# A change to a kernel

A Trainium2 kernel in raw Bass. Each change is traced through the code before it is run; then its result is given, and at the end why.

## The inputs

From the reference program:

~~~python
kernel_name = 'mk_gnn_resnorm_d2_gnn_r32_5ad928'
~~~

The reference program's inputs, by name, type and shape:

~~~text
x: float32 [3125, 256]
src: int32 [50000]
dst: int32 [50000]
L0_gnn_W1: float32 [256, 256]
L0_gnn_b1: float32 [256]
L0_gnn_W2: float32 [256, 256]
L0_gnn_b2: float32 [256]
L0_gnn_W3: float32 [256, 256]
L0_gnn_b3: float32 [256]
L1_gnn_W_self: float32 [256, 256]
L1_gnn_W_neigh: float32 [256, 256]
~~~

## The kernel

This version passes the check below. Parts that the changes do not touch are left out, as marked.

~~~python
import numpy as np
import concourse.bass as bass
from concourse import mybir
from concourse.alu_op_type import AluOpType as ALU
F32 = mybir.dt.float32
F16 = mybir.dt.float16
I32 = mybir.dt.int32
ACT = mybir.ActivationFunctionType
N = 3125
E = 50000
D = 256
TR = 125
NT = N // TR
HB = D // 128
WIN = 20
NW = -(-N // WIN)
AC = NW * WIN
GE = 256
NG = -(-E // GE)
GK = -(-NG // 128)
GL = NG - 128 * (GK - 1)
ELAST = E - GE * (NG - 1)
NS = NW + NG - 1
AHEAD = 3
RING = AHEAD + 1
NSP = NS + RING
UNROLL = 8
assert NS % UNROLL == 0 and E % 128 < 256 and GK == 2
NOWHERE = 40000
ROUND = 1.5 * 2 ** 23
CT = 4
CW = CT * TR
NC = 1 + (NT - 1) // CT
TOPK = 32
GONE = -3.0e38
def chunk(i):
    if isinstance(i, int) and i < 2:
        return (1, CT) if i == 0 else (0, 1)
    return CT * i - (CT - 1), CT
def first_of(i):
    if isinstance(i, int) and i < 2:
        return CT * i
    return CT * i - (CT - 1)
def gnn(nc, x, src, dst, w1, b1, w2, b2, w3, b3, wself, wneigh, out):
    def sb(name, shape, dt):
        return nc.alloc_sbuf_tensor(name, shape, dt).ap()
    def sem(name):
        return nc.alloc_semaphore(name)
    xparts_dram = [nc.dram_tensor(f"xparts{l}", (NT, TR, 2 * D), F16, kind="Internal").ap() for l in range(3)]
    base_dram = nc.dram_tensor("base", (NT, TR, D), F32, kind="Internal").ap()
    AT = sb("AT", [128, NT * AC], F16)
    X = sb("X", [128, NT * 2 * D], F16)
    S = sb("S", [128, 14 * D], F32)
    W = sb("W", [128, HB, 2 * D], F32)
    W3 = sb("W3", [128, HB, D], F32)
    DG = sb("DG", [128, CT * TR], F32)
    B12 = sb("B12", [128, 2, D], F32)
    B3 = sb("B3", [128, D], F32)
    ident = sb("ident", [128, 128], F32)
    ident16 = sb("ident16", [128, TR], F16)
    zero16 = sb("zero16", [128, TR], F16)
    one16 = sb("one16", [128, 1], F16)
    one32 = sb("one32", [128, 1], F32)
    tabs = sb("tabs", [128, 8, NT], F32)
    deg, dinv, sdeg, rdeg, rneigh = (tabs[0:TR, i, :] for i in range(5))
    mhalf = tabs[0:TR, 5, :]
    phalf = tabs[0:TR, 6, :]
    steps_off = sb("steps_off", [1, NS], I32)
    stats = sb("stats", [128, CT, 6], F32)
    mv = sb("mv", [128, CT, 2], F32)
    rstd = sb("rstd", [128, CT], F32)
    top8 = sb("top8", [128, TOPK // 8, 8], F32)
    ATt = AT.rearrange("p (t c) -> p t c", t=NT)
    Xt = X.rearrange("p (t a d) -> p t a d", t=NT, a=2)
    St = S.rearrange("p (k d) -> p k d", d=D)
# ... lines 76 to 89 left out
    KEYS = NT * WIN
# ... lines 91 to 119 left out
    P = nc.alloc_psum_tensor("P", [128, 8, 512], F32).ap()
# ... lines 121 to 124 left out
    s_dc = sem("dve_constants_ready")
    s_v = sem("dve_step_done")
    s_p = sem("pool_step_done")
    s_zero = sem("at_zeroed")
# ... lines 129 to 136 left out
    s_diag = sem("self_loops_added")
# ... lines 138 to 146 left out
    s_aev = sem("chunk_evacuated")
# ... lines 148 to 155 left out
    s_used = sem("operand_tiles_used")
# ... lines 157 to 163 left out
    s_tc = sem("x1_transpose_copied")
    s_hh = sem("self_and_neighbour_ready")
    s_hn = sem("neighbour_copied")
    s_bs = sem("base_ready")
    s_bst = [sem(f"base_stored{i}") for i in range(2)]
    s_sp = sem("sparse_ready")
    s_wn = sem("neighbour_weights_loaded")
    s_nd = sem("self_loops_removed")
    s_topk = sem("topk_step_done")
    s_out = [sem(f"out_stored{i}") for i in range(2)]
    def edge_rows(a, k):
        n = 128 if k == 0 else GL - 1
        return a[128 * k * GE:(128 * k + n) * GE].rearrange("(g e) -> g e", e=GE), n
    def parts_rows(l, t0, nt):
        return xparts_dram[l][bass.ds(t0, nt), :, :].rearrange("t p e -> p t e")
    def tile_rows(a, t0, nt):
        return a[bass.ds(t0, nt), :, :].rearrange("t p d -> p t d")
# ... lines 181 to 185 left out
    NXG = -(-NT // 4)
    def chunks(eng, step):
        for i in range(3):
            step(i, i)
        with eng.Fori(0, (NC - 3) // 2) as turn:
            step(2 * turn + 3, 3)
            step(2 * turn + 4, 4)
    def slot2(k, j):
        return (first_of(k) + j) % 2
    def ring_slots(k, nt):
        return St[0:TR, 4 * (k % 2):4 * (k % 2) + nt, :]
    def ring_tile(k, j):
        return St[0:TR, 4 * (k % 2) + j, :]
    last_parts = [St[0:TR, 8 + r, :].bitcast(F16).rearrange("p (a d) -> p a d", a=2) for r in range(2)]
    neigh_row = St[0:TR, 10, :]
    neigh_left = St[0:TR, 11, :]
    sparse_row = St[0:TR, 12, :]
    x1T = [DG[:, r * 2 * TR:(r + 1) * 2 * TR].rearrange("p (h n) -> p h n", h=2) for r in range(2)]
    def agg_bank(li, h):
        return P[:, 2 * (li % 2) + h, :]
    with nc.Block() as block:
        @block.sync
        def _(sp):
            for q, a in ((0, src), (1, dst)):
                rows, n = edge_rows(a, 0)
                sp.dma_start(ints[0:n, q, 0, :], rows).then_inc(s_edges, 16)
            sp.wait_ge(s_dc, 1)
            for q, a in ((0, src), (1, dst)):
                rows, n = edge_rows(a, 1)
# ... lines 215 to 224 left out
            for a, dest in ((b1, B12[:, 0, :]), (b2, B12[:, 1, :]), (b3, B3[:, :])):
                sp.dma_start(dest, a.rearrange("(o d) -> o d", o=1).broadcast_to([128, D])).then_inc(s_wts, 16)
            sp.wait_ge(s_add, NS + 1)
            for g in range(NXG):
                nt = min(4, NT - 4 * g)
                if g >= 2:
                    sp.wait_ge(s_x1, 4 * (g - 1))
                sp.dma_start(St[0:TR, 4 * (g % 2):4 * (g % 2) + nt, :],
                             tile_rows(x_t, 4 * g, nt)).then_inc(s_xl[g % 2], 16)
            def reload(l):
                for q in range(NC):
                    t0, nt = (0, 1) if q == 0 else (4 * q - 3, CT)
                    i = {0: 1, 1: 0}.get(q, q)
                    if l < 2:
                        sp.wait_ge(s_st, 16 * (NC * l + max(i + 1, 2 if q < 2 else 0)))
                    else:
                        done = first_of(i) + nt
                        sp.wait_ge(s_st3[0], 16 * ((done + 1) // 2))
                        sp.wait_ge(s_st3[1], 16 * (done // 2))
                    sp.wait_ge(s_used, NC * NC * l + NC * (NC - 1) + q + 1)
                    sp.dma_start(Xt[0:TR, t0:t0 + nt, :, :].rearrange("p t a d -> p t (a d)"),
                                 parts_rows(l, t0, nt)).then_inc(s_re[q], 16)
            for l in range(2):
                for i in range(NC):
                    t0, nt = chunk(i)
                    sp.wait_ge(s_ph, NT * l + first_of(i) + nt)
                    sp.wait_ge(s_pl, NT * l + first_of(i) + nt)
                    sp.dma_start(parts_rows(l, t0, nt),
                                 parts_out[0:TR, 0:nt, :, :].rearrange("p j a d -> p j (a d)")).then_inc(s_st, 16)
                    if l == 0 and i == NC - 1:
                        sp.wait_ge(s_wx, NC)
                        for a, dest in ((wself, W[:, :, 0:D]), (wneigh, W[:, :, D:2 * D])):
                            sp.dma_start(dest, a.rearrange("(h p) d -> p h d", p=128)).then_inc(s_wn, 16)
                reload(l)
            def load_ring(i, rows):
                t0, nt = chunk(i)
                sp.dma_start(ring_slots(i, nt), tile_rows(rows, t0, nt)).then_inc(s_xr[i % 2], 16)
            sp.wait_ge(s_wx, 2 * NC)
            load_ring(0, x_t)
            load_ring(1, x_t)
            for i in range(NC):
                t0, nt = chunk(i)
                for j in range(nt):
                    o = first_of(i) + j
                    sp.wait_ge(s_bs, o + 1)
                    sp.dma_start(tile_rows(base_dram, t0 + j, 1), ring_slots(i, nt)[:, j:j + 1, :]
                                 ).then_inc(s_bst[i % 2], 16)
                    sp.wait_ge(s_ph, 2 * NT + o + 1)
                    sp.wait_ge(s_pl, 2 * NT + o + 1)
                    sp.dma_start(parts_rows(2, t0 + j, 1), last_parts[o % 2].rearrange("p a d -> p (a d)")
                                 .unsqueeze(1)).then_inc(s_st3[o % 2], 16)
                if i + 2 < NC:
                    sp.wait_ge(s_bst[i % 2], 16 * sum(chunk(c)[1] for c in range(i % 2, i + 1, 2)))
                    load_ring(i + 2, x_t)
            reload(2)
            for r in range(2):
                sp.wait_ge(s_bst[r], 16 * sum(chunk(c)[1] for c in range(r, NC, 2)))
            load_ring(0, base_dram)
            load_ring(1, base_dram)
            for i in range(NC):
                t0, nt = chunk(i)
                sp.wait_ge(s_ln, NT + first_of(i) + nt)
                sp.dma_start(tile_rows(out_t, t0, nt), ring_slots(i, nt)).then_inc(s_out[i % 2], 16)
                if i + 2 < NC:
# ... lines 289 to 293 left out
        def _(pool):
            done = [0]
            def link(ins):
                done[0] += 1
                ins.then_inc(s_p, 1)
                pool.wait_ge(s_p, done[0])
            link(pool.memset(ident[:, :], 0.0))
            link(pool.affine_select(out=ident[:, :], in_=ident[:, :], compare_op=ALU.not_equal, fill=1.0,
                                    base=0, pattern=[[-1, 128]], channel_multiplier=1))
            link(pool.iota(iota_s, pattern=[[1, NS]], base=0, channel_multiplier=0,
                           allow_small_or_imprecise_dtypes=True))
            link(pool.iota(gidx, pattern=[[128, 2]], base=0, channel_multiplier=1,
                           allow_small_or_imprecise_dtypes=True))
            link(pool.iota(iota_key, pattern=[[1, KEYS]], base=1, channel_multiplier=0,
                           allow_small_or_imprecise_dtypes=True))
            pool.iota(iota_lo, pattern=[[1, 128]], base=0, channel_multiplier=0,
                      allow_small_or_imprecise_dtypes=True).then_inc(s_pc, 1)
            half = NT * AC // 4
            pool.memset(AT[:, 0:2 * half].bitcast(F32), 0.0).then_inc(s_zero, 1)
            pool.wait_ge(s_tab, 1)
            pool.sem_inc(s_lo, 1)
            with pool.Fori(0, NS // UNROLL) as turn:
                s = turn * UNROLL
                pool.wait_ge(s_lo, s + 1)
                pool.nop(nofuse=True)
                pool.tensor_copy(turn_lo, steptab[:, 1, :, bass.ds(s, UNROLL)]).then_inc(s_turn, 1)
                pool.wait_ge(s_turn, turn + 1)
                for u in range(UNROLL):
                    pool.wait_ge(s_key, s + u + 1)
                    pool.nop(nofuse=True)
                    for h in range(2):
                        last = pool.tensor_scalar(lohot[:, u % RING, h, 0:TR], iota_lo[:, 0:TR],
                                                  turn_lo[:, h, u:u + 1], None, ALU.is_equal)
                    last.then_inc(s_lo, 1)
            pool.wait_ge(s_degc, 1)
            link(pool.tensor_tensor(dinv, deg, mhalf, ALU.pow))
            pool.tensor_tensor(sdeg, deg, phalf, ALU.pow).then_inc(s_pow, 1)
            def finish_rstd(k, li, nt):
                pool.wait_ge(s_mv, li + 1)
                pool.nop(nofuse=True)
                pool.tensor_scalar(rstd[0:TR, 0:nt], mv[0:TR, 0:nt, 1], 1e-5, None, ALU.add).then_inc(s_p, 1)
                pool.wait_ge(s_p, done[0] + 1 + li)
                pool.tensor_tensor(rstd[0:TR, 0:nt], rstd[0:TR, 0:nt], mhalf[:, 0:nt], ALU.pow).then_inc(s_rs, 1)
            def layer3(i, k):
                t0, nt = chunk(i)
                if k == 0:
                    pool.wait_ge(s_wts, 16 * 6)
                pool.wait_ge(s_xr[k % 2], 8 * (i + 2 - k % 2))
                pool.tensor_tensor(ring_slots(k, nt), ring_slots(k, nt),
                                   B3[0:TR, :].unsqueeze(1).broadcast_to([TR, nt, D]), ALU.add).then_inc(s_xb, 1)
                finish_rstd(k, i, nt)
                for j in range(nt):
                    o = first_of(i) + j
                    pool.wait_ge(s_ph, 2 * NT + o + 1)
                    pool.tensor_tensor(last_parts[slot2(k, j)][:, 1, :], sparse_row,
                                       last_parts[slot2(k, j)][:, 0, :], ALU.subtract).then_inc(s_pl, 1)
            chunks(pool, layer3)
            def layer4(i, k):
                finish_rstd(k, NC + i, chunk(i)[1])
            chunks(pool, layer4)
        @block.scalar
        def _(act):
            with act.Fori(0, NS // UNROLL) as turn:
                s = turn * UNROLL
                for u in range(UNROLL):
                    act.wait_ge(s_cnt, s + u + 1)
                    act.activation(counted[0:TR, u % RING, :], P[0:TR, u % RING, 0:KEYS], ACT.Copy).then_inc(s_cp, 1)
            for c in range(NXG):
                n = min(CW, N - CW * c)
                act.wait_ge(s_drow, c + 1)
                act.activation(S[0:1, 8 * D + 512 * (c % 2):8 * D + 512 * (c % 2) + n], P[0:1, c % 2, 0:n],
                               ACT.Copy).then_inc(s_dcp, 1)
            act.wait_ge(s_rd, 1)
            for t in range(NT):
                act.wait_ge(s_xl[t // 4 % 2], 16 * (t // 8 + 1))
                act.activation(Xt[0:TR, t, 0, :], St[0:TR, t % 8, :], ACT.Copy,
                               scale=dinv[:, t:t + 1]).then_inc(s_xh, 1)
            def high_parts(i, k, l):
                t0, nt = chunk(i)
                act.wait_ge(s_wx, NC * l + i + 1)
                if l or k:
                    act.wait_ge(s_st, 16 * (NC * l + i))
                for j in range(nt):
                    act.activation(parts_out[0:TR, j, 0, :], P[0:TR, 6 + j // 2, (j % 2) * D:(j % 2 + 1) * D],
                                   ACT.Copy, scale=rdeg[:, bass.ds(t0 + j, 1)]).then_inc(s_ph, 1)
            def layer1(i, k):
                t0, nt = chunk(i)
                act.wait_ge(s_used, NC * (i + 1))
                if k:
                    act.wait_ge(s_w1, i)
                act.activation(aggT[:, :, 0:nt * TR], P[:, 2 * (k % 2):2 * (k % 2) + 2, 0:nt * TR],
                               ACT.Copy).then_inc(s_aev, 1)
                high_parts(i, k, 0)
            chunks(act, layer1)
            chunks(act, lambda i, k: high_parts(i, k, 1))
            def layer3(i, k):
                nt = chunk(i)[1]
                def copy_transposed(j):
                    o = first_of(i) + j
                    act.wait_ge(s_tr, o + 1)
                    act.activation(x1T[slot2(k, j)], P[:, 4 + slot2(k, j), 0:2 * TR]
                                   .rearrange("p (h n) -> p h n", h=2), ACT.Copy).then_inc(s_tc, 1)
                copy_transposed(0)
                for j in range(nt):
                    o = first_of(i) + j
                    act.wait_ge(s_bs, o + 1)
                    if k or j:
                        act.wait_ge(s_sp, o)
                    act.activation(neigh_row, P[0:TR, 6 + slot2(k, j), D:2 * D], ACT.Copy).then_inc(s_hn, 1)
                    if j + 1 < nt:
                        copy_transposed(j + 1)
                    act.wait_ge(s_sp, o + 1)
                    if k >= 3:
                        act.wait_ge(s_st3[slot2(k, j)], 8 * (o - slot2(k, j)))
                    elif o >= 2:
                        act.wait_ge(s_st3[o % 2], 16 * (o // 2))
                    act.activation(last_parts[slot2(k, j)][:, 0, :], sparse_row, ACT.Copy).then_inc(s_ph, 1)
            chunks(act, layer3)
        @block.vector
        def _(dve):
            done = [0]
            def link(ins):
                done[0] += 1
                ins.then_inc(s_v, 1)
                dve.wait_ge(s_v, done[0])
            dve.memset(ints[0:GL, 0, 1, :], 0)
            link(dve.memset(ints[0:GL, 1, 1, :], NOWHERE))
            dve.memset(lastd[0:1, 0:1], 0)
            dve.memset(mhalf, -0.5)
            dve.memset(phalf, 0.5)
            dve.memset(zero16[:, :], 0.0)
            dve.memset(one16[:, :], 1.0)
            dve.memset(one32[:, :], 1.0).then_inc(s_dc, 1)
            quarter = NT * AC // 4
            dve.memset(steptab[:, :, :, NS:NSP], 0.0)
            dve.memset(AT[:, 2 * quarter:4 * quarter].bitcast(F32), 0.0).then_inc(s_zero, 1)
            dve.wait_ge(s_edges, 16 * 6)
            dve.wait_ge(s_prev, 32)
            dve.wait_ge(s_pc, 1)
            srcf, dstf = flts[:, 0, :, :], flts[:, 1, :, :]
            for k, n in ((0, 128), (1, GL)):
                dve.tensor_copy(srcf[0:n, k, :], ints[0:n, 0, k, :])
# ... lines 436 to 454 left out
                link(dve.scalar_tensor_tensor(gprev[0:n, k:k + 1], gprev[0:n, k:k + 1], -1.0,
                                              gidx[0:n, k:k + 1], ALU.add, ALU.add))
                link(dve.tensor_scalar(tmpk[0:n, :], iota_s[0:n, :], gprev[0:n, k:k + 1], None, ALU.is_gt))
                link(dve.scalar_tensor_tensor(grouphot[0:n, k, :], iota_s[0:n, :], gend[0:n, k:k + 1],
                                              tmpk[0:n, :], ALU.is_le, ALU.mult))
                dve.tensor_scalar(gcol16[0:n, k, :], iota_s[0:n, 0:128], 0.0, gidx[0:n, k:k + 1],
                                  ALU.mult, ALU.add).then_inc(s_v, 1)
                done[0] += 1
            dve.tensor_copy(ident16[:, :], ident[:, 0:TR]).then_inc(s_diag, 1)
            dve.wait_ge(s_sel, 1)
            link(dve.scalar_tensor_tensor(bstep, P[:, 6, 0:NS], -1.0, iota_s, ALU.mult, ALU.add))
            link(dve.tensor_scalar(steps_off[0:1, :], bstep[0:1, :], float(WIN), None, ALU.mult))
            for h in range(2):
                link(dve.tensor_tensor(tmpk, bstep, P[:, 4 + h, 0:NS], ALU.is_equal))
                link(dve.scalar_tensor_tensor(steptab[:, 0, h, 0:NS], P[:, h, 0:NS], 1.0, tmpk,
# ... lines 470 to 472 left out
            def keyhots(s, slot):
                for h in range(2):
                    last = dve.tensor_scalar(keyhot[:, slot, h, :], iota_key,
                                             steptab[:, 0, h, bass.ds(s, 1)], None, ALU.is_equal)
                last.then_inc(s_key, 1)
            for s in range(AHEAD):
                keyhots(s, s)
            dve.wait_ge(s_zero, 2)
            dve.sem_inc(s_add, 1)
            with dve.Fori(0, NS // UNROLL) as turn:
# ... lines 483 to 487 left out
                for u in range(UNROLL):
                    keyhots(s + u + AHEAD, (u + AHEAD) % RING)
                    dve.wait_ge(s_cp, s + u + 1)
                    dve.wait_ge(s_add, s + u + 1)
                    place = ATt[0:TR, :, bass.ds(cols[u], WIN)]
                    dve.tensor_tensor(place, place, counted[0:TR, u % RING, :]
                                      .rearrange("p (t c) -> p t c", c=WIN), ALU.add).then_inc(s_add, 1)
            def diagonal(op, s_done):
                step = AC + TR
                d = AT[0:TR, 0:(NT - 1) * step].rearrange("p (t c) -> p t c", c=step)[:, :, 0:TR]
                dve.tensor_tensor(d, d, ident16[0:TR, :].unsqueeze(1).broadcast_to([TR, NT - 1, TR]), op)
                d = AT[0:TR, (NT - 1) * step:(NT - 1) * step + TR]
                dve.tensor_tensor(d, d, ident16[0:TR, :], op).then_inc(s_done, 1)
            dve.wait_ge(s_add, NS + 1)
            diagonal(ALU.add, s_diag)
            dve.wait_ge(s_dcol, 1)
            link(dve.tensor_copy(deg, P[0:TR, 2, 0:NT]))
            dve.sem_inc(s_degc, 1)
            link(dve.reciprocal(rdeg, deg))
            link(dve.tensor_scalar(rneigh, deg, -1.0, 1.0, ALU.add, ALU.max))
            link(dve.reciprocal(rneigh, rneigh))
            dve.wait_ge(s_pow, 1)
            dve.sem_inc(s_rd, 1)
            for t in range(NT):
                dve.wait_ge(s_xh, t + 1)
                dve.scalar_tensor_tensor(Xt[0:TR, t, 1, :], St[0:TR, t % 8, :], dinv[:, t:t + 1],
                                         Xt[0:TR, t, 0, :], ALU.mult, ALU.subtract).then_inc(s_x1, 1)
            def diagonals(i):
                t0, nt = chunk(i)
                for j in range(nt):
                    last = dve.tensor_scalar(DGt[0:TR, j, :], ident[0:TR, 0:TR], sdeg[:, bass.ds(t0 + j, 1)],
                                             None, ALU.mult)
                last.then_inc(s_dg, 1)
            def low_parts(i, l):
                t0, nt = chunk(i)
                for j in range(nt):
                    if j % 2 == 0:
                        dve.wait_ge(s_ph, NT * l + first_of(i) + min(j + 2, nt))
                    dve.scalar_tensor_tensor(parts_out[0:TR, j, 1, :],
                                             P[0:TR, 6 + j // 2, (j % 2) * D:(j % 2 + 1) * D],
                                             rdeg[:, bass.ds(t0 + j, 1)], parts_out[0:TR, j, 0, :],
                                             ALU.mult, ALU.subtract).then_inc(s_pl, 1)
            def layer1(i, k):
                nt = chunk(i)[1]
                if k:
                    dve.wait_ge(s_w1, i)
                diagonals(i)
                dve.wait_ge(s_w1, i + 1)
                if k:
                    dve.wait_ge(s_wx, i)
                dve.tensor_scalar(hT[:, :, 0:nt * TR], P[:, 4:6, 0:nt * TR], 0.0, None, ALU.max).then_inc(s_h, 1)
                low_parts(i, 0)
            chunks(dve, layer1)
            def layer2(i, k):
                nt = chunk(i)[1]
                if k:
                    dve.wait_ge(s_used, NC * (NC + i))
                diagonals(i)
                dve.wait_ge(s_used, NC * (NC + i + 1))
                dve.wait_ge(s_wx, NC + i)
                b = 2 * ((NC + k) % 2)
                dve.tensor_scalar(hT[:, :, 0:nt * TR], P[:, b:b + 2, 0:nt * TR], 0.0, None, ALU.max
                                  ).then_inc(s_h, 1)
                low_parts(i, 1)
            chunks(dve, layer2)
            def normalise(i, k, li, bank, scale, count):
                t0, nt = chunk(i)
                base = done[0]
                for j in range(nt):
                    last = dve.scalar_tensor_tensor(ring_tile(k, j),
                                                    P[0:TR, bank + j // 2, (j % 2) * D:(j % 2 + 1) * D],
                                                    scale[:, bass.ds(t0 + j, 1)], ring_tile(k, j),
                                                    ALU.mult, ALU.add)
                last.then_inc(s_aev, 1)
                dve.wait_ge(s_aev, NC + li + 1)
                for j in range(nt):
                    last = dve.bn_stats(stats[0:TR, j, :], ring_tile(k, j))
                last.then_inc(s_v, 1)
                dve.wait_ge(s_v, base + li + 1)
                dve.nop(nofuse=True)
                for j in range(nt):
                    last = dve.bn_aggr(mv[0:TR, j, :], stats[0:TR, j, :])
                last.then_inc(s_mv, 1)
                dve.wait_ge(s_rs, li + 1)
                dve.wait_ge(s_mv, li + 1)
                for j in range(nt):
                    dve.tensor_scalar(ring_tile(k, j), ring_tile(k, j), mv[0:TR, j, 0:1], rstd[0:TR, j:j + 1],
                                      ALU.subtract, ALU.mult).then_inc(s_ln, 1)
            rounds = TOPK // 8
            s_top = s_topk
            def layer3(i, k):
                t0, nt = chunk(i)
                dve.wait_ge(s_used, NC * (2 * NC + i + 1))
                dve.wait_ge(s_xb, i + 1)
                normalise(i, k, i, 2 * ((2 * NC + k) % 2), dinv, 0)
                for j in range(nt):
                    o = first_of(i) + j
                    dve.wait_ge(s_hh, o + 1)
                    dve.tensor_tensor(ring_tile(k, j), ring_tile(k, j), P[0:TR, 6 + slot2(k, j), 0:D], ALU.add
                                      ).then_inc(s_bs, 1)
                    dve.wait_ge(s_hn, o + 1)
                    dve.nop(nofuse=True)
                    n = (2 * rounds) * o
                    row = neigh_row
                    for r in range(rounds):
                        dve.max(top8[0:TR, r, :], row).then_inc(s_top, 1)
                        dve.wait_ge(s_top, n + 2 * r + 1)
                        dve.nop(nofuse=True)
                        dve.match_replace(neigh_left, top8[0:TR, r, :], row, GONE).then_inc(s_top, 1)
                        dve.wait_ge(s_top, n + 2 * r + 2)
                        dve.nop(nofuse=True)
                        row = neigh_left
                    dve.wait_ge(s_pl, 2 * NT + o)
                    dve.scalar_tensor_tensor(sparse_row, neigh_left, GONE, neigh_row, ALU.is_le, ALU.mult
                                             ).then_inc(s_sp, 1)
            chunks(dve, layer3)
            dve.wait_ge(s_used, NC * (3 * NC))
            diagonal(ALU.subtract, s_nd)
            def layer4(i, k):
                dve.wait_ge(s_used, NC * (3 * NC + i + 1))
                dve.wait_ge(s_xr[k % 2], 16 * (4 - k % 2) + 8 * (i + 2 - k % 2))
                normalise(i, k, NC + i, 2 * ((3 * NC + k) % 2), rneigh, NT)
            chunks(dve, layer4)
        @block.tensor
        def _(pe):
            pe.wait_ge(s_diag, 1)
            blocks = ((0, 128), (1, GL))
            for q in range(3):
# ... lines 616 to 623 left out
            with pe.Fori(0, NS // UNROLL) as turn:
                s = turn * UNROLL
                for u in range(UNROLL):
# ... lines 627 to 631 left out
                    last.then_inc(s_cnt, 1)
            pe.wait_ge(s_diag, 2)
            for c in range(NXG):
                n = min(CW, N - CW * c)
# ... lines 636 to 647 left out
            def agg_group(k, l, t0, nt, tile, n, first, final):
                if first and l >= 2:
                    for j in range(0, nt, 2):
                        w = min(2, nt - j) * D
                        pe.matmul(P[0:TR, 2 * (k % 2) + j // 2, 0:w], zero16[0:TR, :], AT[0:TR, 0:w],
                                  start=True, stop=False)
                for u in range(n):
                    t = tile + u
                    if l < 2:
                        rhs = AT[0:TR, bass.ds(t * AC + t0 * TR, nt * TR)]
                        for h in range(2):
                            for a in range(2):
                                lhs = X[0:TR, bass.ds(t * 2 * D + a * D + h * 128, 128)]
                                last = pe.matmul(P[:, 2 * (k % 2) + h, 0:nt * TR], lhs, rhs,
                                                 start=first and u == 0 and a == 0,
                                                 stop=final and u == n - 1 and a == 1)
                    else:
                        for j in range(nt):
                            lhs = AT[0:TR, bass.ds(t * AC + (t0 + j) * TR, TR)]
                            for a in range(2):
                                rhs = X[0:TR, bass.ds(t * 2 * D + a * D, D)]
                                last = pe.matmul(P[0:TR, 2 * (k % 2) + j // 2, (j % 2) * D:(j % 2 + 1) * D],
                                                 lhs, rhs, start=False,
                                                 stop=final and u == n - 1 and a == 1
                                                 and (j % 2 == 1 or j == nt - 1))
                return last
            def aggregate(i, k, l, between):
                t0, nt = chunk(i)
                kk = NC * l + k
                for q in range(NC):
                    if k == 0 and l == 0:
                        pe.wait_ge(s_x1, 4 * q + 1)
                    elif k == 0:
                        pe.wait_ge(s_re[q], 16 * l)
                    last = agg_group(kk, l, t0, nt, 0 if q == 0 else 4 * q - 3, 1 if q == 0 else CT,
                                     q == 0, q == NC - 1)
                    last.then_inc(s_used, 1)
                    between(q)
            def diag_bias(bank, l, nt):
                for h in range(2):
                    for j in range(nt):
                        pe.matmul(P[:, bank + h, j * TR:(j + 1) * TR], B12[0:TR, l, 128 * h:128 * h + 128],
                                  DGt[0:TR, j, :], start=False, stop=False)
            def apply_w1(i):
                t0, nt = chunk(i)
                pe.wait_ge(s_aev, i + 1)
                pe.wait_ge(s_dg, i + 1)
                for kt in range(2):
                    for h in range(2):
                        last = pe.matmul(P[:, 4 + h, 0:nt * TR], W[:, kt, 128 * h:128 * h + 128],
                                         aggT[:, kt, 0:nt * TR], start=kt == 0, stop=kt == 1)
                    if kt == 0:
                        diag_bias(4, 0, nt)
                last.then_inc(s_w1, 1)
            def next_operand(i, l):
                nt = chunk(i)[1]
                pe.wait_ge(s_h, NC * l + i + 1)
                if not (isinstance(i, int) and i == 0 and l == 0):
                    pe.wait_ge(s_pl, NT * l + first_of(i))
                for j in range(nt):
                    for kt in range(2):
                        w = W[:, kt, D:2 * D] if l == 0 else W3[:, kt, :]
                        last = pe.matmul(P[0:TR, 6 + j // 2, (j % 2) * D:(j % 2 + 1) * D],
                                         hT[:, kt, j * TR:(j + 1) * TR], w, start=kt == 0, stop=kt == 1)
                last.then_inc(s_wx, 1)
            pe.wait_ge(s_wts, 16 * 6)
            def layer1(i, k):
                def between(q):
                    if k and q == 2:
                        apply_w1(i - 1)
                    if k and q == 5:
                        next_operand(i - 1, 0)
                if k >= 2:
                    pe.wait_ge(s_aev, i - 1)
                aggregate(i, k, 0, between)
            chunks(pe, layer1)
            apply_w1(NC - 1)
            next_operand(NC - 1, 0)
            def layer2(i, k):
                def between(q):
                    if k and q == 3:
                        next_operand(i - 1, 1)
                    if q == 5:
                        pe.wait_ge(s_dg, NC + i + 1)
                        diag_bias(2 * ((NC + k) % 2), 1, chunk(i)[1])
                pe.wait_ge(*((s_aev, 6 + i) if k < 2 else (s_h, NC + i - 1)))
                aggregate(i, k, 1, between)
            chunks(pe, layer2)
            next_operand(NC - 1, 1)
            def transpose_x1(i, k, j):
                o = first_of(i) + j
                pe.wait_ge(s_ln, o + 1)
                if k or j >= 2:
                    pe.wait_ge(s_tc, o - 1)
                for h in range(2):
                    last = pe.transpose(P[:, 4 + slot2(k, j), h * TR:(h + 1) * TR],
                                        ring_tile(k, j)[:, 128 * h:128 * h + 128], ident[0:TR, 0:TR])
                last.then_inc(s_tr, 1)
            def self_and_neighbour(i, k, j):
                o = first_of(i) + j
                pe.wait_ge(s_tc, o + 1)
                if k or j >= 2:
                    pe.wait_ge(s_bs, o - 1)
                    pe.wait_ge(s_hn, o - 1)
                for h in range(2):
                    last = pe.matmul(P[0:TR, 6 + slot2(k, j), :], x1T[slot2(k, j)][:, h, :], W[:, h, :],
                                     start=h == 0, stop=h == 1)
                last.then_inc(s_hh, 1)
            def tile_work(i, k, q):
                nt = chunk(i)[1]
                if 1 <= q <= nt:
                    transpose_x1(i, k, q - 1)
                if 2 <= q <= nt + 1:
                    self_and_neighbour(i, k, q - 2)
            def layer3(i, k):
                pe.wait_ge(*((s_h, 2 * NC - 1 + i) if k < 2 else (s_aev, NC + i - 1)))
                prev = {1: 0, 2: 1, 3: 2, 4: 3}
                aggregate(i, k, 2, (lambda q: tile_work(i - 1, prev[k], q)) if k else (lambda q: None))
            pe.wait_ge(s_wn, 32)
            chunks(pe, layer3)
            for q in range(1, CT + 2):
                tile_work(NC - 1, 4, q)
            pe.wait_ge(s_nd, 1)
            def layer4(i, k):
                pe.wait_ge(s_aev, 2 * NC + i - 1)
                aggregate(i, k, 3, lambda q: None)
            chunks(pe, layer4)
def kernel(x, src, dst, L0_gnn_W1, L0_gnn_b1, L0_gnn_W2, L0_gnn_b2, L0_gnn_W3, L0_gnn_b3, L1_gnn_W_self,
           L1_gnn_W_neigh):
    import concourse.bacc as bacc
    from concourse.bass_utils import run_bass_kernel_spmd as run
    nc = bacc.Bacc("TRN2", target_bir_lowering=False, num_devices=1)
    arrays, args = {}, []
    given = [("x", x), ("src", src), ("dst", dst), ("w1", L0_gnn_W1), ("b1", L0_gnn_b1), ("w2", L0_gnn_W2),
             ("b2", L0_gnn_b2), ("w3", L0_gnn_W3), ("b3", L0_gnn_b3), ("wself", L1_gnn_W_self),
             ("wneigh", L1_gnn_W_neigh)]
    for name, a in given:
        a = np.ascontiguousarray(a)
        arrays[f"in_{name}"] = a
        args.append(nc.dram_tensor(f"in_{name}", a.shape, mybir.dt.from_np(a.dtype), kind="ExternalInput").ap())
    args.append(nc.dram_tensor("out", (N, D), F32, kind="ExternalOutput").ap())
    gnn(nc, *args)
    r = run(nc, [arrays], core_ids=[0])
    return r.results[0]["out"]
~~~

## The check

Each version is built for the chip and then run in the instruction-level simulator with its race detector on. The run must end, and the outputs must be finite and agree with the reference within bounds. A version can fail by a data race, a semaphore race, a deadlock, NaN or inf, wrong values, a read of memory that it has not written, or a refusal by the build. The simulator fills memory that was never written with NaN and refuses most reads of bytes that still belong to an earlier tile.

## Change 1, to the kernel above

~~~diff
--- before.py
+++ after.py
@@ -32,6 +32,7 @@
 CW = CT * TR
 NC = 1 + (NT - 1) // CT
 TOPK = 32
+ZERO_SPLIT = NT * AC // 20 * 8
 GONE = -3.0e38
 def chunk(i):
     if isinstance(i, int) and i < 2:
@@ -59,7 +60,9 @@
     ident = sb("ident", [128, 128], F32)
     ident16 = sb("ident16", [128, TR], F16)
     zero16 = sb("zero16", [128, TR], F16)
+    minus16 = sb("minus16", [128, TR], F16)
     one16 = sb("one16", [128, 1], F16)
+    zero32 = sb("zero32", [128, 1], F32)
     one32 = sb("one32", [128, 1], F32)
     tabs = sb("tabs", [128, 8, NT], F32)
     deg, dinv, sdeg, rdeg, rneigh = (tabs[0:TR, i, :] for i in range(5))
@@ -168,7 +171,6 @@
     s_bst = [sem(f"base_stored{i}") for i in range(2)]
     s_sp = sem("sparse_ready")
     s_wn = sem("neighbour_weights_loaded")
-    s_nd = sem("self_loops_removed")
     s_topk = sem("topk_step_done")
     s_out = [sem(f"out_stored{i}") for i in range(2)]
     def edge_rows(a, k):
@@ -197,7 +199,7 @@
     def ring_tile(k, j):
         return St[0:TR, 4 * (k % 2) + j, :]
     last_parts = [St[0:TR, 8 + r, :].bitcast(F16).rearrange("p (a d) -> p a d", a=2) for r in range(2)]
-    neigh_row = St[0:TR, 10, :]
+    neigh_row = [St[0:TR, 10, :], St[0:TR, 13, :]]
     neigh_left = St[0:TR, 11, :]
     sparse_row = St[0:TR, 12, :]
     x1T = [DG[:, r * 2 * TR:(r + 1) * 2 * TR].rearrange("p (h n) -> p h n", h=2) for r in range(2)]
@@ -231,8 +233,8 @@
                     sp.wait_ge(s_x1, 4 * (g - 1))
                 sp.dma_start(St[0:TR, 4 * (g % 2):4 * (g % 2) + nt, :],
                              tile_rows(x_t, 4 * g, nt)).then_inc(s_xl[g % 2], 16)
-            def reload(l):
-                for q in range(NC):
+            def reload(l, groups):
+                for q in groups:
                     t0, nt = (0, 1) if q == 0 else (4 * q - 3, CT)
                     i = {0: 1, 1: 0}.get(q, q)
                     if l < 2:
@@ -247,6 +249,8 @@
             for l in range(2):
                 for i in range(NC):
                     t0, nt = chunk(i)
+                    if i == NC - 1:
+                        reload(l, range(NC - 1))
                     sp.wait_ge(s_ph, NT * l + first_of(i) + nt)
                     sp.wait_ge(s_pl, NT * l + first_of(i) + nt)
                     sp.dma_start(parts_rows(l, t0, nt),
@@ -255,7 +259,7 @@
                         sp.wait_ge(s_wx, NC)
                         for a, dest in ((wself, W[:, :, 0:D]), (wneigh, W[:, :, D:2 * D])):
                             sp.dma_start(dest, a.rearrange("(h p) d -> p h d", p=128)).then_inc(s_wn, 16)
-                reload(l)
+                reload(l, [NC - 1])
             def load_ring(i, rows):
                 t0, nt = chunk(i)
                 sp.dma_start(ring_slots(i, nt), tile_rows(rows, t0, nt)).then_inc(s_xr[i % 2], 16)
@@ -264,6 +268,8 @@
             load_ring(1, x_t)
             for i in range(NC):
                 t0, nt = chunk(i)
+                if i == NC - 1:
+                    reload(2, range(NC - 1))
                 for j in range(nt):
                     o = first_of(i) + j
                     sp.wait_ge(s_bs, o + 1)
@@ -276,7 +282,7 @@
                 if i + 2 < NC:
                     sp.wait_ge(s_bst[i % 2], 16 * sum(chunk(c)[1] for c in range(i % 2, i + 1, 2)))
                     load_ring(i + 2, x_t)
-            reload(2)
+            reload(2, [NC - 1])
             for r in range(2):
                 sp.wait_ge(s_bst[r], 16 * sum(chunk(c)[1] for c in range(r, NC, 2)))
             load_ring(0, base_dram)
@@ -308,8 +314,7 @@
                            allow_small_or_imprecise_dtypes=True))
             pool.iota(iota_lo, pattern=[[1, 128]], base=0, channel_multiplier=0,
                       allow_small_or_imprecise_dtypes=True).then_inc(s_pc, 1)
-            half = NT * AC // 4
-            pool.memset(AT[:, 0:2 * half].bitcast(F32), 0.0).then_inc(s_zero, 1)
+            pool.memset(AT[:, 0:ZERO_SPLIT].bitcast(F32), 0.0).then_inc(s_zero, 1)
             pool.wait_ge(s_tab, 1)
             pool.sem_inc(s_lo, 1)
             with pool.Fori(0, NS // UNROLL) as turn:
@@ -353,6 +358,10 @@
             chunks(pool, layer4)
         @block.scalar
         def _(act):
+            act.wait_ge(s_dc, 1)
+            n = (NT * AC - ZERO_SPLIT) // 2
+            act.activation(AT[:, ZERO_SPLIT:].bitcast(F32), zero32[:, :].broadcast_to([128, n]), ACT.Copy
+                           ).then_inc(s_zero, 1)
             with act.Fori(0, NS // UNROLL) as turn:
                 s = turn * UNROLL
                 for u in range(UNROLL):
@@ -393,21 +402,30 @@
                     act.wait_ge(s_tr, o + 1)
                     act.activation(x1T[slot2(k, j)], P[:, 4 + slot2(k, j), 0:2 * TR]
                                    .rearrange("p (h n) -> p h n", h=2), ACT.Copy).then_inc(s_tc, 1)
-                copy_transposed(0)
-                for j in range(nt):
+                def copy_neighbour(j):
                     o = first_of(i) + j
                     act.wait_ge(s_bs, o + 1)
-                    if k or j:
-                        act.wait_ge(s_sp, o)
-                    act.activation(neigh_row, P[0:TR, 6 + slot2(k, j), D:2 * D], ACT.Copy).then_inc(s_hn, 1)
-                    if j + 1 < nt:
-                        copy_transposed(j + 1)
+                    if k or j >= 2:
+                        act.wait_ge(s_sp, o - 1)
+                    act.activation(neigh_row[slot2(k, j)], P[0:TR, 6 + slot2(k, j), D:2 * D], ACT.Copy
+                                   ).then_inc(s_hn, 1)
+                def high_part(j):
+                    o = first_of(i) + j
                     act.wait_ge(s_sp, o + 1)
                     if k >= 3:
                         act.wait_ge(s_st3[slot2(k, j)], 8 * (o - slot2(k, j)))
                     elif o >= 2:
                         act.wait_ge(s_st3[o % 2], 16 * (o // 2))
                     act.activation(last_parts[slot2(k, j)][:, 0, :], sparse_row, ACT.Copy).then_inc(s_ph, 1)
+                for j in range(min(2, nt)):
+                    copy_transposed(j)
+                for j in range(nt + 2):
+                    if j < nt:
+                        copy_neighbour(j)
+                    if j + 2 < nt:
+                        copy_transposed(j + 2)
+                    if j >= 1 and j - 1 < nt:
+                        high_part(j - 1)
             chunks(act, layer3)
         @block.vector
         def _(dve):
@@ -423,10 +441,9 @@
             dve.memset(phalf, 0.5)
             dve.memset(zero16[:, :], 0.0)
             dve.memset(one16[:, :], 1.0)
+            dve.memset(zero32[:, :], 0.0)
             dve.memset(one32[:, :], 1.0).then_inc(s_dc, 1)
-            quarter = NT * AC // 4
             dve.memset(steptab[:, :, :, NS:NSP], 0.0)
-            dve.memset(AT[:, 2 * quarter:4 * quarter].bitcast(F32), 0.0).then_inc(s_zero, 1)
             dve.wait_ge(s_edges, 16 * 6)
             dve.wait_ge(s_prev, 32)
             dve.wait_ge(s_pc, 1)
@@ -460,6 +477,7 @@
                 dve.tensor_scalar(gcol16[0:n, k, :], iota_s[0:n, 0:128], 0.0, gidx[0:n, k:k + 1],
                                   ALU.mult, ALU.add).then_inc(s_v, 1)
                 done[0] += 1
+            dve.tensor_scalar(minus16[:, :], ident[:, 0:TR], -1.0, None, ALU.mult)
             dve.tensor_copy(ident16[:, :], ident[:, 0:TR]).then_inc(s_diag, 1)
             dve.wait_ge(s_sel, 1)
             link(dve.scalar_tensor_tensor(bstep, P[:, 6, 0:NS], -1.0, iota_s, ALU.mult, ALU.add))
@@ -492,14 +510,12 @@
                     place = ATt[0:TR, :, bass.ds(cols[u], WIN)]
                     dve.tensor_tensor(place, place, counted[0:TR, u % RING, :]
                                       .rearrange("p (t c) -> p t c", c=WIN), ALU.add).then_inc(s_add, 1)
-            def diagonal(op, s_done):
-                step = AC + TR
-                d = AT[0:TR, 0:(NT - 1) * step].rearrange("p (t c) -> p t c", c=step)[:, :, 0:TR]
-                dve.tensor_tensor(d, d, ident16[0:TR, :].unsqueeze(1).broadcast_to([TR, NT - 1, TR]), op)
-                d = AT[0:TR, (NT - 1) * step:(NT - 1) * step + TR]
-                dve.tensor_tensor(d, d, ident16[0:TR, :], op).then_inc(s_done, 1)
             dve.wait_ge(s_add, NS + 1)
-            diagonal(ALU.add, s_diag)
+            step = AC + TR
+            d = AT[0:TR, 0:(NT - 1) * step].rearrange("p (t c) -> p t c", c=step)[:, :, 0:TR]
+            dve.tensor_tensor(d, d, ident16[0:TR, :].unsqueeze(1).broadcast_to([TR, NT - 1, TR]), ALU.add)
+            d = AT[0:TR, (NT - 1) * step:(NT - 1) * step + TR]
+            dve.tensor_tensor(d, d, ident16[0:TR, :], ALU.add).then_inc(s_diag, 1)
             dve.wait_ge(s_dcol, 1)
             link(dve.tensor_copy(deg, P[0:TR, 2, 0:NT]))
             dve.sem_inc(s_degc, 1)
@@ -574,35 +590,36 @@
                     dve.tensor_scalar(ring_tile(k, j), ring_tile(k, j), mv[0:TR, j, 0:1], rstd[0:TR, j:j + 1],
                                       ALU.subtract, ALU.mult).then_inc(s_ln, 1)
             rounds = TOPK // 8
-            s_top = s_topk
             def layer3(i, k):
                 t0, nt = chunk(i)
                 dve.wait_ge(s_used, NC * (2 * NC + i + 1))
                 dve.wait_ge(s_xb, i + 1)
                 normalise(i, k, i, 2 * ((2 * NC + k) % 2), dinv, 0)
-                for j in range(nt):
-                    o = first_of(i) + j
-                    dve.wait_ge(s_hh, o + 1)
+                def base(j):
+                    dve.wait_ge(s_hh, first_of(i) + j + 1)
                     dve.tensor_tensor(ring_tile(k, j), ring_tile(k, j), P[0:TR, 6 + slot2(k, j), 0:D], ALU.add
                                       ).then_inc(s_bs, 1)
+                base(0)
+                for j in range(nt):
+                    o = first_of(i) + j
+                    if j + 1 < nt:
+                        base(j + 1)
                     dve.wait_ge(s_hn, o + 1)
                     dve.nop(nofuse=True)
                     n = (2 * rounds) * o
-                    row = neigh_row
+                    row = neigh_row[slot2(k, j)]
                     for r in range(rounds):
-                        dve.max(top8[0:TR, r, :], row).then_inc(s_top, 1)
-                        dve.wait_ge(s_top, n + 2 * r + 1)
+                        dve.max(top8[0:TR, r, :], row).then_inc(s_topk, 1)
+                        dve.wait_ge(s_topk, n + 2 * r + 1)
                         dve.nop(nofuse=True)
-                        dve.match_replace(neigh_left, top8[0:TR, r, :], row, GONE).then_inc(s_top, 1)
-                        dve.wait_ge(s_top, n + 2 * r + 2)
+                        dve.match_replace(neigh_left, top8[0:TR, r, :], row, GONE).then_inc(s_topk, 1)
+                        dve.wait_ge(s_topk, n + 2 * r + 2)
                         dve.nop(nofuse=True)
                         row = neigh_left
                     dve.wait_ge(s_pl, 2 * NT + o)
-                    dve.scalar_tensor_tensor(sparse_row, neigh_left, GONE, neigh_row, ALU.is_le, ALU.mult
-                                             ).then_inc(s_sp, 1)
+                    dve.scalar_tensor_tensor(sparse_row, neigh_left, GONE, neigh_row[slot2(k, j)], ALU.is_le,
+                                             ALU.mult).then_inc(s_sp, 1)
             chunks(dve, layer3)
-            dve.wait_ge(s_used, NC * (3 * NC))
-            diagonal(ALU.subtract, s_nd)
             def layer4(i, k):
                 dve.wait_ge(s_used, NC * (3 * NC + i + 1))
                 dve.wait_ge(s_xr[k % 2], 16 * (4 - k % 2) + 8 * (i + 2 - k % 2))
@@ -679,6 +696,12 @@
                         pe.wait_ge(s_x1, 4 * q + 1)
                     elif k == 0:
                         pe.wait_ge(s_re[q], 16 * l)
+                    if l == 3 and q == NC - 1:
+                        for j in range(nt):
+                            for a in range(2):
+                                pe.matmul(P[0:TR, 2 * (kk % 2) + j // 2, (j % 2) * D:(j % 2 + 1) * D],
+                                          minus16[0:TR, :], X[0:TR, bass.ds((t0 + j) * 2 * D + a * D, D)],
+                                          start=False, stop=False)
                     last = agg_group(kk, l, t0, nt, 0 if q == 0 else 4 * q - 3, 1 if q == 0 else CT,
                                      q == 0, q == NC - 1)
                     last.then_inc(s_used, 1)
@@ -711,6 +734,8 @@
                                          hT[:, kt, j * TR:(j + 1) * TR], w, start=kt == 0, stop=kt == 1)
                 last.then_inc(s_wx, 1)
             pe.wait_ge(s_wts, 16 * 6)
+            def before(i, k):
+                return (i - 1, k - 1) if k else (NC - 1, NC - 1)
             def layer1(i, k):
                 def between(q):
                     if k and q == 2:
@@ -720,20 +745,17 @@
                 if k >= 2:
                     pe.wait_ge(s_aev, i - 1)
                 aggregate(i, k, 0, between)
-            chunks(pe, layer1)
-            apply_w1(NC - 1)
-            next_operand(NC - 1, 0)
             def layer2(i, k):
                 def between(q):
-                    if k and q == 3:
-                        next_operand(i - 1, 1)
+                    if k == 0 and q == 0:
+                        apply_w1(NC - 1)
+                    if q == 3:
+                        next_operand(before(i, k)[0], 1 if k else 0)
                     if q == 5:
                         pe.wait_ge(s_dg, NC + i + 1)
                         diag_bias(2 * ((NC + k) % 2), 1, chunk(i)[1])
                 pe.wait_ge(*((s_aev, 6 + i) if k < 2 else (s_h, NC + i - 1)))
                 aggregate(i, k, 1, between)
-            chunks(pe, layer2)
-            next_operand(NC - 1, 1)
             def transpose_x1(i, k, j):
                 o = first_of(i) + j
                 pe.wait_ge(s_ln, o + 1)
@@ -755,22 +777,30 @@
                 last.then_inc(s_hh, 1)
             def tile_work(i, k, q):
                 nt = chunk(i)[1]
-                if 1 <= q <= nt:
-                    transpose_x1(i, k, q - 1)
-                if 2 <= q <= nt + 1:
-                    self_and_neighbour(i, k, q - 2)
+                for j in range(nt):
+                    if q == max(2, j + 1):
+                        transpose_x1(i, k, j)
+                    if q == j + 3:
+                        self_and_neighbour(i, k, j)
             def layer3(i, k):
+                def between(q):
+                    if k == 0 and q == 3:
+                        next_operand(NC - 1, 1)
+                    if k:
+                        tile_work(i - 1, k - 1, q)
+                    if k == 0 and q == 3:
+                        pe.wait_ge(s_wn, 32)
                 pe.wait_ge(*((s_h, 2 * NC - 1 + i) if k < 2 else (s_aev, NC + i - 1)))
-                prev = {1: 0, 2: 1, 3: 2, 4: 3}
-                aggregate(i, k, 2, (lambda q: tile_work(i - 1, prev[k], q)) if k else (lambda q: None))
-            pe.wait_ge(s_wn, 32)
+                aggregate(i, k, 2, between)
+            def layer4(i, k):
+                def between(q):
+                    if k == 0:
+                        tile_work(NC - 1, 4, q + 1)
+                pe.wait_ge(s_aev, 2 * NC + i - 1)
+                aggregate(i, k, 3, between)
+            chunks(pe, layer1)
+            chunks(pe, layer2)
             chunks(pe, layer3)
-            for q in range(1, CT + 2):
-                tile_work(NC - 1, 4, q)
-            pe.wait_ge(s_nd, 1)
-            def layer4(i, k):
-                pe.wait_ge(s_aev, 2 * NC + i - 1)
-                aggregate(i, k, 3, lambda q: None)
             chunks(pe, layer4)
 def kernel(x, src, dst, L0_gnn_W1, L0_gnn_b1, L0_gnn_W2, L0_gnn_b2, L0_gnn_W3, L0_gnn_b3, L1_gnn_W_self,
            L1_gnn_W_neigh):
~~~

### Trace

1. Hunks in order.
- `ZERO_SPLIT`, `minus16` and `zero32` are added. `s_nd` goes. `neigh_row` becomes two rows, S slots 10 and 13.
- SP: `reload(l, groups)` is split. Groups 0..5 are issued before chunk 6 is stored, group 6 after.
- Pool zeroes AT below the split, ACT the rest. The DVE memset goes.
- ACT layer3 is reordered into `copy_neighbour`, `copy_transposed(j + 2)` and `high_part(j - 1)`.
- DVE: `zero32` and `minus16` are written, and `base(j + 1)` runs before the top-k of j. The diagonal subtraction is removed.
- PE: `minus16` matmuls run in layer 4 at the last q. `apply_w1(NC-1)`, `next_operand(NC-1, ...)` and the last `tile_work` move into the next layer's `between`, and `tile_work` has a new schedule.

2. Numbers: NT=25, NW=157, AC=3140, NG=196, NS=352, NC=7. Chunks are (1,4), (0,1), (5,4) ... (21,4); `first_of` is 0,4,5,9,13,17,21.

3. AT zeroing. NT*AC=78500, and 78500//20*8=31400. Pool covers 15700 words and ACT n=(78500-31400)//2=23550 words, which meet exactly at byte 62800, 4-byte aligned. The ACT free count is below 64K. `zero32` is written ahead of the `one32` memset that raises `s_dc`; DVE is strict FIFO, and ACT waits `s_dc`. `s_zero` still gets two increments, and DVE waits for 2 before any add into AT.

4. Space. AT 157000 + X 25600 + S 14336 + W 4096 + W3 2048 + DG 2000 + B12 2048 + B3 1024 + ident 512 + ident16 and zero16 500 + ones 6 + tabs 800 + steps_off 1408 + stats, mv, rstd and top8 272 = 211650. The new tensors bring 254, giving 211904, or roughly 212100 if each is padded to 32 bytes. The usable space is about 208 KiB (the Trainium skill, SBUF). It fits if the left-out lines 76 to 119 hold only views; `steptab` alone needs 5696 bytes and could not have fitted as its own tensor. A small risk stays.

5. Layer 1 to 2. Does the early reload overwrite X still in use? For q it waits `s_used` at 42+q+1, which is chunk 6's read of group q, the last in that layer. `s_st` must reach 16*6 for q=5; stores 0..5 are already issued, and each is serialised by ACT's `s_st` wait before it rewrites parts_out. The overwrite is ordered.

6. PE layer 2, i=0: kk=7, banks 2,3. It waits `s_aev` 6, so chunk 5 (banks 2,3) has been evacuated. Group 0 runs on `s_re[0]`. `apply_w1(6)` waits `s_aev` 7 and `s_dg` 7 and writes banks 4,5; DVE raised `s_dg` 7 after reading chunk 5 from those banks. At q=3 `next_operand(6, 0)` needs `s_h` 7 and `s_pl` 21, then `s_wx` is 7. At q=5 `s_dg` 8 comes from DVE after its `s_w1` 7 wait, so DG is free. At q=6 `s_re[6]` needs chunk 6 stored, which needs `s_wx` 7, already given at q=3. No cycle. The open group in banks 2,3 is not disturbed, since the inserted matmuls with start use banks 4 to 7.
W is reloaded after `s_wx` 7, by which time apply_w1(6) and next_operand(6, 0) are over.

7. Layer 2 to 3: i=0 has kk=14, banks 0,1, wait `s_h` 13. That is layer-2 chunk 5 (kk=10, banks 0,1) read. At q=3 `next_operand(6, 1)` needs `s_h` 14, whose `s_used` 98 is complete. Then store and reload of group 6 follow before q=6. i=1 waits `s_h` 14 for banks 2,3. `s_wn` is waited at k=0, before any use of the new W at k=1.

8. `tile_work`, nt=4: q=2 T0,T1; q=3 S0,T2; q=4 S1,T3; q=5 S2; q=6 S3. nt=1: q=2 T0, q=3 S0. All tiles are covered within q 0..6. In layer 4 the argument is q+1, so S3 lands at q=5, before the `s_re[6]` wait at q=6 that depends on it.

9. Is `x1T` overwritten while read? ACT's `copy_transposed(j + 2)` follows `copy_neighbour(j)`, which waits `s_bs` o+1; DVE raised that after `s_hh` o+1, so the matmul on that slot has finished. At the next chunk's first two copies the last tiles' `copy_neighbour` has run; chunk 1 (o=4) then chunk 2 (o=5,6) also holds. Banks 4+slot: T(o) waits `s_tc` o-1. Banks 6+slot: S(o) waits `s_bs` and `s_hn` o-1. DVE and ACT share bank 6+slot but are ordered: ACT waits `s_bs`, and PE waits `s_hn` before it refills the bank for DVE's next read.

10. `neigh_row`: ACT rewrites a slot after `s_sp` o-1, the sparse step of o-2. The first two writes follow `s_bs`, hence PE's whole layer-2 tail. What else slot 13 held lies in left-out lines; whatever of layers 1 and 2 it was, that chain passes `s_re[6]`. `neigh_left`: match_replace of o+1 could now follow the sparse step of o without ACT's `s_sp` wait, yet it waits on `s_topk` from a max queued after that step, and FIFO closes it. `sparse_row` is guarded by `s_pl` 50+o, which follows `s_ph`.

11. Deadlock walk for o=0..3: B0,B1 need S0,S1; top-k 0 needs `s_hn` 1; B2 needs S2, whose copy T2 follows `copy_neighbour(0)`. ACT at j=1 wants T3 before `high_part(0)`; PE T3 needs S1, `s_tc` 2 and `s_ln` 4, which DVE raises before B0. STT(1) needs `high_part(0)`, which then runs. For nt=1: neighbour, then `high_part(0)` at j=1. Progress everywhere.

12. SP at layer 3, i=6: `reload(2, range(6))`, q=5: done=21, 11 even and 10 odd stores, exactly those issued. `s_used` up to 146 was passed in PE's layer3 i=6. The reload waits on nothing of chunk 6, and PE's layer 4 q=0..5 is fed. PE layer 4 i=0, banks 2,3, waits `s_aev` 13, chunk 5 normalised; i=1 waits 14.

13. Diagonal: AT keeps +I, so out tile T needs -X[T] for both parts. `minus16` with X tile t0+j, a=0,1, start=False, into the same half-bank gives that. At q=6 all `s_re` have been waited, so every X tile is new. The group opened with zero16 at q=0 and closes after. fp16 operands match; `minus16` is ordered by `s_diag` 1.

14. Forecast: no fault was found. The riskiest new access is the early `reload` of X under a running layer, closed by the `s_used` wait with `+ q + 1`. What remains is space and the unseen views. A pass is expected.

Verdict before the run: it passes the check (chance of passing: 85 in 100).

### Result

The version passed the check.

## Why change 1 passed

A near version deadlocked:

~~~text
DeadlockException: Deadlock detected!
simulate(): machine quiescent with 14 timeline(s) still parked — deadlock:
  Core 0: SP waits for ACT, ACT waits for PE, PE waits for SP.
  The program has branches, so an instruction said to be still to come may never run.
  Core 0: SP is stuck at I-99 (EventSemaphore, just before kernel.py:254): high_parts_ready (Sem132) is 21 and must be >= 25. ACT I-771 (Activation, kernel.py:382) adds 1 on each pass of its loop, and ACT is stuck in that loop at I-802; 41 more instructions would add to it.
[cut]
~~~

From that version to this one:

~~~diff
--- before.py
+++ after.py
@@ -234,6 +234,6 @@
                 sp.dma_start(St[0:TR, 4 * (g % 2):4 * (g % 2) + nt, :],
                              tile_rows(x_t, 4 * g, nt)).then_inc(s_xl[g % 2], 16)
-            def reload(l):
-                for q in range(NC):
+            def reload(l, groups):
+                for q in groups:
                     t0, nt = (0, 1) if q == 0 else (4 * q - 3, CT)
                     i = {0: 1, 1: 0}.get(q, q)
@@ -250,4 +250,6 @@
                 for i in range(NC):
                     t0, nt = chunk(i)
+                    if i == NC - 1:
+                        reload(l, range(NC - 1))
                     sp.wait_ge(s_ph, NT * l + first_of(i) + nt)
                     sp.wait_ge(s_pl, NT * l + first_of(i) + nt)
@@ -258,5 +260,5 @@
                         for a, dest in ((wself, W[:, :, 0:D]), (wneigh, W[:, :, D:2 * D])):
                             sp.dma_start(dest, a.rearrange("(h p) d -> p h d", p=128)).then_inc(s_wn, 16)
-                reload(l)
+                reload(l, [NC - 1])
             def load_ring(i, rows):
                 t0, nt = chunk(i)
@@ -267,4 +269,6 @@
             for i in range(NC):
                 t0, nt = chunk(i)
+                if i == NC - 1:
+                    reload(2, range(NC - 1))
                 for j in range(nt):
                     o = first_of(i) + j
@@ -279,5 +283,5 @@
                     sp.wait_ge(s_bst[i % 2], 16 * sum(chunk(c)[1] for c in range(i % 2, i + 1, 2)))
                     load_ring(i + 2, x_t)
-            reload(2)
+            reload(2, [NC - 1])
             for r in range(2):
                 sp.wait_ge(s_bst[r], 16 * sum(chunk(c)[1] for c in range(r, NC, 2)))
@@ -792,5 +796,5 @@
                 def between(q):
                     if k == 0:
-                        tile_work(NC - 1, 4, q)
+                        tile_work(NC - 1, 4, q + 1)
                 pe.wait_ge(s_aev, 2 * NC + i - 1)
                 aggregate(i, k, 3, between)
~~~

PE now runs the tail of chunk 6 (`apply_w1(NC - 1)`, `next_operand(NC - 1, ...)`) inside the next layer's first aggregation. By q=3 that aggregation has already waited on `s_re[0]` to `s_re[3]`. SP must therefore reload those groups before it waits for chunk 6's parts. The line that keeps this right is `reload(l, range(NC - 1))`, placed ahead of `sp.wait_ge(s_ph, NT * l + first_of(i) + nt)`. Only group 6 is left behind, and PE needs it at q=6.

The near version reloaded every group after that store. Its message shows SP needing `high_parts_ready` >= 25 with 21 present: 21 + 4 at l=0, chunk 6. ACT waits for PE, whose `next_operand` would raise `s_wx` to 7. PE waits for SP. The printed part names no semaphore for PE, but the code leaves only `s_re[0]`, the first wait on SP in layer 2, ahead of `apply_w1(NC - 1)`. The rule comes from the code and the message: no engine may wait for something that lies behind its own blocked wait.

The early overwrite of X is safe because SP waits `s_used` at `NC * NC * l + NC * (NC - 1) + q + 1`, chunk 6's use of that group.

The layer 3 to 4 boundary has the same shape. `reload(2, range(NC - 1))` feeds q=0 to 5, and `tile_work(NC - 1, 4, q + 1)` puts tile 3 at q=5, before the `s_re[6]` wait. Breaking only this boundary: not run.

On a chip. No chip run of this version is shown, and a pass in the simulator leaves that open.

The trace in hindsight. The forecast was right. Steps 6, 8 and 12 decided it: `next_operand(6, 0)` at q=3 before `s_re[6]`, the last tile at q=5, and groups 0 to 5 fed without chunk 6. Step 5 closed the overwrite of X with waits 43 to 49 on `s_used` at l=0.

No step fails in a way that touches the verdict. Step 12 is too broad where it says that the reload waits on nothing of chunk 6: it waits on `s_used` 141 to 146, chunk 6's own layer 3 reads, and only needs nothing of chunk 6's tail or stores. Recounted: 31400 + 47100 = 78500 AT columns, 211650 + 254 = 211904 bytes, `s_used` 146 and 11 + 10 stores for q=5.

Step 4 (space) and step 10 (other uses of slot 13) rested on left-out lines. The result settles that the build found room, and that the simulator met no race on that slot in this run.

To carry over. When an engine's tail work moves into the next layer's loop, list the waits that the loop meets before the moved call, and check that each producer can meet them without that call's result, including the producer's own program order.
